# A change to a kernel

A Trainium2 kernel in Tile. Each change is traced through the code before it is run; then its result is given, and at the end why.

## The inputs

From the reference program:

~~~python
kernel_name = 'mk_adj_preln_d2_adj_512_122af1'
def setup_inputs(seed: int = 0):
    np.random.seed(seed)
    _w = jnp.asarray
    def _rec_inputs():
        import jax
        import jax.numpy as jnp
        _gk = jax.random.key(seed)
        x = -0.0002928 + 1 * jax.random.normal(jax.random.fold_in(_gk, 1), (3327, 512), jnp.float32)
        _a = jax.random.bernoulli(jax.random.fold_in(_gk, 2), 0.00480914, (3327, 3327))
        _a = jnp.logical_or(_a, jnp.swapaxes(_a, -1, -2))
        _a = jnp.logical_or(_a, jnp.eye(3327, dtype=bool))
        _af = _a.astype(jnp.float32)
        _af = _af * jax.random.uniform(jax.random.fold_in(_gk, 3), (3327, 3327), jnp.float32, 0.05, 5.41998)
        adj = _af
        return x, adj
    x, adj = _rec_inputs()
    def _L0_gnn_setup():
        import jax, jax.numpy as jnp
        import numpy as np
        N = 8192
        D = 512
        key = jax.random.key(seed)
        ks = jax.random.split(key, 6)
        s = 1.0 / np.sqrt(D)
        return {'x': jax.random.normal(ks[0], (N, D), jnp.float32), 'spatial_encoding': jax.random.normal(ks[1], (N, N), jnp.float32), 'edge_encoding': jax.random.normal(ks[2], (N, N), jnp.float32), 'Wq': jax.random.normal(ks[3], (D, D), jnp.float32) * s, 'bq': jnp.zeros((D,), jnp.float32), 'Wk': jax.random.normal(ks[4], (D, D), jnp.float32) * s, 'bk': jnp.zeros((D,), jnp.float32), 'Wv': jax.random.normal(ks[5], (D, D), jnp.float32) * s, 'bv': jnp.zeros((D,), jnp.float32)}
    _L0_gnn_all = _L0_gnn_setup()
    _L0_gnn_in = {k: v for k, v in _L0_gnn_all.items() if k in ('Wq', 'bq', 'Wk', 'bk', 'Wv', 'bv', )}
    del _L0_gnn_all
    def _L1_gnn_setup():
        import jax, jax.numpy as jnp
        import numpy as np
        N = 4096
        D_IN = 512
        D_OUT = 512
        key = jax.random.key(seed)
        k1, k2, k3 = jax.random.split(key, 3)
        X = jax.random.normal(k1, (N, D_IN), dtype=jnp.float32)
        A = jax.random.uniform(k2, (N, N), dtype=jnp.float32)
        W = jax.random.normal(k3, (D_OUT, D_IN), dtype=jnp.float32) * (1.0 / np.sqrt(D_IN))
        return {'X': X, 'A': A, 'W': W}
    _L1_gnn_all = _L1_gnn_setup()
    _L1_gnn_in = {k: v for k, v in _L1_gnn_all.items() if k in ('W', )}
    del _L1_gnn_all
    return {
        "x": x,
        "adj": adj,
        "L0_gnn_Wq": _L0_gnn_in["Wq"],
        "L0_gnn_bq": _L0_gnn_in["bq"],
        "L0_gnn_Wk": _L0_gnn_in["Wk"],
        "L0_gnn_bk": _L0_gnn_in["bk"],
        "L0_gnn_Wv": _L0_gnn_in["Wv"],
        "L0_gnn_bv": _L0_gnn_in["bv"],
        "L1_gnn_W": _L1_gnn_in["W"],
    }
~~~

## The kernel

This version passes the check below. Parts that the changes do not touch are left out, as marked.

~~~python
import itertools
import math
from contextlib import ExitStack, contextmanager
import concourse.bass as bass
import concourse.tile as tile
from concourse import mybir
from concourse.masks import make_identity
from concourse._compat import with_exitstack
F32 = mybir.dt.float32
AF = mybir.ActivationFunctionType
ALU = mybir.AluOpType
AX = mybir.AxisListType
P = 128
# ... lines 14 to 17 left out
ORDER = ("p5", "p1", "p6", "p7", "p2", "p3", "p4")
B_OF = {"p1": "B11", "p2": "B21", "p3": "B22", "p4": "T4", "p5": "T1", "p6": "T2", "p7": "T3"}
A_OF = {"p1": "A11", "p2": "A12", "p3": "S4", "p4": "A22", "p5": "S1", "p6": "S2", "p7": "S3"}
SUMS = ("S3", "S1", "S2", "S4")
HALF = 13
PAIRS = 6
# ... lines 24 to 44 left out
):
    nc = tc.nc
    NP, D = x.shape
    DC = D // P
    NT = NP // P
    scale = 1.0 / math.sqrt(D)
    E = D // 2
    arena = ctx.enter_context(tc.tile_pool(name="arena", bufs=1))
    banks = ctx.enter_context(tc.tile_pool(name="banks", bufs=1, space=bass.MemoryType.PSUM))
    def large(k, shape, name):
        return arena.tile(shape, F32, name=name, tag=f"large{k}")
    def mid(k, shape, name):
        return arena.tile(shape, F32, name=name, tag=f"mid{k}")
    def half(k, shape, name):
        return arena.tile(shape, F32, name=name, tag=f"half{k}")
    def bank(k, name):
        return banks.tile([P, BW], F32, name=name, tag=f"bank{k}")
    def ring(*slots):
        turn = itertools.cycle(slots)
# ... lines 64 to 68 left out
    def in_order(*engines):
        traced = nc.cur_bb.bb.instructions
        before = traced[-1]
        yield
        begin = next(k for k in reversed(range(len(traced))) if traced[k] is before) + 1
        last = {}
        for ins in traced[begin:]:
            if ins.engine in engines:
                if ins.engine in last:
                    tc.add_manual_dep(ins, last[ins.engine].name,
                                      mybir.DependencyInfo(mybir.DependencyClass.NoSync, mybir.DependencyReason.DATA),
                                      reason="in_order")
                last[ins.engine] = ins
    const = ctx.enter_context(tc.tile_pool(name="const", bufs=1))
    dram = ctx.enter_context(tc.tile_pool(name="dram", bufs=1, space=bass.MemoryType.DRAM))
# ... lines 84 to 105 left out
    rowd = [[dram.tile([P, D], F32, name=f"row{g}_{i}") for i in range(NT)] for g in range(3)]
    normd = {k: [dram.tile([1, 2 * 4 * P], F32, name=f"norm{m}_{k}") for m in range(2)] for k in range(4)}
    t2d = [[dram.tile([P, 4, P], F32, name=f"t2{g}_{t}") for t in range(PAIRS + 1)] for g in range(3)]
    def four_sums(o, g):
        yield nc.vector.tensor_add(o[:, 0:2], g[:, 0:4:3], g[:, 1:2].to_broadcast([P, 2, g.shape[-1]]))
        yield nc.vector.tensor_add(o[:, 2], o[:, 1], g[:, 0])
        yield nc.vector.tensor_add(o[:, 3], o[:, 2], g[:, 2])
    def four_differences(b, first=0):
        if first == 0:
            yield nc.vector.tensor_sub(b[4], b[0], b[1])
        yield nc.vector.tensor_add(b[5], b[3], b[4])
        yield nc.vector.tensor_sub(b[6], b[1], b[3])
        yield nc.vector.tensor_sub(b[7], b[2], b[5])
# ... lines 119 to 121 left out
    def norm(src, kept=None):
        st = small.tile([P, 6], F32, name="st")
        nc.vector.bn_stats(st, src)
        mv = small.tile([P, 2], F32, name="mv") if kept is None else kept
        nc.vector.bn_aggr(mv, st)
        ve = small.tile([P, 1], F32, name="ve")
        nc.vector.tensor_scalar(ve, mv[:, 1:2], EPS, None, op0=ALU.add)
        rstd = small.tile([P, 1], F32, name="rstd") if kept is None else kept[:, 1:2]
        nc.gpsimd.tensor_tensor(rstd, ve, mhalf, op=ALU.pow)
        def bias():
# ... lines 132 to 134 left out
        return rstd, bias
    PACKS = ((0, 4), (4, 3), (7, 3), (10, 3))
    TURN = (1, 2, 0, 3)
    A = {"m1": 0, "p2": 1, "p4": 2, "p5": 3, "p6": 4, "p7": 5, "p3": 6}
    B = {"m1": 0, "p2": 2, "p3": 3, "p5": 4, "p6": 5, "p7": 6, "p4": 7}
    hp = [large(k, [P, 7, 2, n * P], f"hp{k}") for k, (_, n) in enumerate(PACKS)]
    def h_of(t, product, c):
        k = next(k for k, (a, n) in enumerate(PACKS) if a <= t < a + n)
        o = (t - PACKS[k][0]) * P
        return hp[k][:, A[product], c, o : o + P]
    def psum_ring(*ks):
        turn = itertools.cycle(ks)
        return lambda name: bank(next(turn), name)
    x_bank, y_bank, z_bank, tp_bank = psum_ring(0, 1), psum_ring(2, 3), psum_ring(4, 5), psum_ring(6, 7)
    class Chain:
        before = None
        def __init__(self, product, first, more, last):
# ... lines 152 to 154 left out
            product(Z, "p5", True)
            first(3, Z, -1)
            product(X, "p2", True)
            more(0, X)
            product(Y, "p6", False)
            first(1, Y, -1)
            Chain.finish()
            product(Z, "p3", False)
            more(1, Z)
            product(Y, "p7", False)
            more(3, Y)
            def rest():
                product(Y, "p4", False)
                first(2, Y, 1)
                last()
            Chain.before = rest
# ... lines 171 to 186 left out
    for c in range(DC):
# ... lines 188 to 191 left out
        if c > 0:
            for (_, i), queue in zip(order[2 * c - 2 : 2 * c], (nc.sync, nc.scalar)):
# ... lines 194 to 198 left out
    idle = bank(5, "idle")
    for _ in range(8):
        nc.tensor.matmul(idle[:, :P], zero, zero, start=True, stop=True)
    def h_transposed(k, tp_bank=tp_bank):
        a, n = PACKS[k]
        for _, i in (o for o in order if o[0] == k):
            xt = first.pop(i) if i in first else load_x(i)
            rstd, bias = norm(xt)
            ht = n_ring([P, D], "ht")
            nc.scalar.activation(ht, xt, AF.Relu, bias=bias(), scale=rstd)
            nc.sync.dma_start(rowd[0][ROW[i]], ht)
# ... lines 210 to 219 left out
            yield
# ... lines 221 to 226 left out
    class Turned:
        def __init__(self, k):
# ... lines 229 to 231 left out
            for _, i in (o for o in order if o[0] == k):
                xt = load_x(i)
                rstd, bias = norm(xt, stats[:, :, i // HALF * n + i % HALF - a])
                ht = n_ring([P, D], "ht")
                nc.scalar.activation(ht, xt, AF.Relu, bias=bias(), scale=rstd)
                self.row = nc.sync.dma_start(rowd[0][ROW[i]], ht)
            self.stats = stats
        def turn(self):
            k, stats, n = self.k, self.stats, PACKS[self.k][1]
            pt, by_row = tp_bank("tp"), half(3, [P, P], "by_row")
            for m in range(2):
                nc.tensor.transpose(pt[: 2 * n, m * P : (m + 1) * P], stats[:, m], ident)
                rows = by_row[32 * m : 32 * m + 2 * n]
                nc.scalar.copy(rows, pt[: 2 * n, m * P : (m + 1) * P])
                nc.sync.dma_start(normd[k][m][0, : 2 * self.w].rearrange("(i p) -> i p", p=P), rows)
        def load(self):
# ... lines 248 to 250 left out
            for y, blocks in enumerate(((a11, a12), (self.other, a22))):
                c0 = ROW[y * HALF + PACKS[k][0]] * P
                xs = xT[:, c0 : c0 + w].rearrange("(z c p) e -> z p c e", z=2, p=P)
                for z, to in enumerate(blocks):
                    after(nc.sync.dma_start(to, xs[z]), self.row)
            self.norms = []
            for m in range(2):
                self.norms.append(half(m, [P, 2, BW], "norms")[:, :, :w])
                self.loaded = nc.sync.dma_start(
                    self.norms[m], normd[k][m][0:1, : 2 * w].rearrange("a (y e) -> a y e", y=2).to_broadcast([P, 2, w]))
        def parts(self):
            o, (a11, a12, a22, s1, s2, s3, s4) = self.other, (hp[self.k][:, j] for j in range(7))
            mean, by = ([e[:, y : y + 1].to_broadcast([P, 2, self.w]) for y in range(2)] for e in self.norms)
            nc.gpsimd.tensor_sub(a11, a11, mean[0])
            nc.gpsimd.tensor_sub(a12, a12, mean[0])
            def scaled(v, y):
                return nc.vector.scalar_tensor_tensor(v, v, 0.0, by[y], op0=ALU.max, op1=ALU.mult)
            yield nc.vector.tensor_sub(a22, a22, mean[1])
            yield scaled(a22, 1)
            yield nc.vector.tensor_sub(o, o, mean[1])
            yield scaled(o, 1)
            yield nc.vector.tensor_add(s1, a22, o)
            yield scaled(a11, 0)
            yield nc.vector.tensor_add(s2, s1, a11)
            yield scaled(a12, 0)
            yield nc.vector.tensor_add(s4, a12, s2)
            yield nc.vector.tensor_add(s3, a11, o)
    def project_q(k, beside=iter(()), late=0):
# ... lines 279 to 281 left out
        places = itertools.count()
        def place():
            if next(places) >= late:
                next(beside, None)
        def chain(o):
            def product(ps, name, start):
                for c in range(2):
                    nc.tensor.matmul(ps[:, :w], M[B[name]][:, c, o * P : (o + 1) * P], hp[k][:, A[name], c],
                                     start=start and c == 0, stop=c == 1, skip_group_check=True)
            def first(j, ps, sign):
                d = 2 * (j % 2) + o
                nc.scalar.activation(qs[j][:, o, :w], ps[:, :w], AF.Identity, bias=u[:, d : d + 1], scale=float(sign))
                place()
            def more(j, ps):
                nc.vector.tensor_add(qs[j][:, o, :w], qs[j][:, o, :w], ps[:, :w])
                place()
            def last():
# ... lines 299 to 305 left out
            Chain(product, first, more, last)
        for o in range(2):
            chain(o)
    ps = [bank(k, "mm") for k in range(DC)]
    begun = h_transposed(TURN[0], psum_ring(6, 7, 4, 5))
    weighed = half(12, [P, D], "weighed")
    for c in range(DC):
        if c == DC - 1:
            for _ in itertools.islice(begun, 4):
# ... lines 315 to 317 left out
        else:
            nc.vector.scalar_tensor_tensor(weighed, w_k[c // 2][:, c % 2], bq_sb[:, c : c + 1], weighed,
                                           op0=ALU.mult, op1=ALU.add)
# ... lines 321 to 323 left out
    for r in range(DC):
        for z in range(2):
            turned = -scale if r < 2 and z == 0 else scale
            nc.scalar.mul(M[2 * (r // 2) + z][:, r % 2], ps[r][:, z * E : (z + 1) * E], turned)
    nc.vector.scalar_tensor_tensor(M[4], M[0], -1.0, M[1], op0=ALU.mult, op1=ALU.subtract)
# ... lines 329 to 332 left out
    pu = bank(0, "pu")
    for r in range(DC):
        nc.tensor.matmul(pu[:, r : r + 1], weighed[:, r * P : (r + 1) * P], ones, start=True, stop=True)
    nc.vector.tensor_scalar(u, pu[:, :DC], scale, None, op0=ALU.mult)
# ... lines 337 to 344 left out
    with in_order(nc.vector.engine):
        parts = fourth.parts()
        project_q(TURN[2], parts, 4)
        for _ in parts:
# ... lines 349 to 365 left out
    def more_queries(n, qt):
        wd = Q[groups[n][0]]
        qt += [half(k, [P, 2, Q[0]], "qt")[:, :, :wd] for k in q_slots[n % 2][4:]]
        for _ in four_differences(qt):
            yield
        nc.scalar.mul(qt[0], qt[0], -1.0)
        yield
    def adjacency(s, q, t):
        wd, c = Q[s], q * Q[s]
        g = [take([P, 2, Q[0]], f"g{k}")[:, :, :wd] for k, take in enumerate(g_rings)]
# ... lines 376 to 380 left out
    class Pair:
# ... lines 382 to 386 left out
        def to(self, dst):
            return dst[self.s][self.t][:, :, self.c : self.c + self.wd]
        def sum_of_adjacency(self, m):
# ... lines 390 to 393 left out
            parts = ((0, 0), (0, 1)) if m == 0 else ((1, 1), (0, 1))
            nc.vector.tensor_add(o, *(g[k][:, y] for k, y in parts))
            for k, y in parts:
# ... lines 397 to 399 left out
            if m == 1:
                nc.sync.dma_start(self.to(sumd)[:, 0:2], self.o)
        def multiply(self, qt):
            wd, g = self.wd, self.g
            a = [g[0][:, 0], g[0][:, 1], g[1][:, 0], g[1][:, 1]]
            def product(ps, name, start):
                for k in range(2):
                    nc.tensor.matmul(ps[:, :wd], h_of(self.t, name, k), qt[B[name]][:, k], start=start and k == 0,
                                     stop=k == 1, skip_group_check=True)
            def first(n, ps, sign):
                nc.vector.scalar_tensor_tensor(a[n], a[n], 2.0, ps[:, :wd], op0=ALU.mult,
                                               op1=ALU.add if sign > 0 else ALU.subtract)
                if n == 2:
                    nc.scalar.activation(g[1], g[1], AF.Exp, **({"bias": pad} if self.t == HALF - 1 else {}))
                    nc.sync.dma_start(self.to(pd)[:, 0:2], g[1])
# ... lines 415 to 424 left out
        def s1(self):
            s1 = self.g[0][:, 1]
            nc.vector.tensor_add(s1, s1, self.g[1][:, 1])
            nc.sync.dma_start(self.to(pd)[:, 2:4], self.g[0])
        def s2(self):
            nc.vector.tensor_add(self.e[:, 1], self.g[0][:, 0], self.g[0][:, 1])
            nc.sync.dma_start(self.to(pd)[:, 4:6], self.e)
        def s4(self):
            self.last = fours[:, self.t % 2, : self.wd]
            nc.vector.tensor_add(self.last, self.e[:, 1], self.g[1][:, 0])
            nc.sync.dma_start(self.to(pd)[:, 6], self.last)
        def gather(self, m):
            if self.t == 0 and m == 0:
                Pair.acc = acc_ring([P, 2, Q[0]], "acc")[:, :, : self.wd]
            acc, new = Pair.acc, self.last if m else self.g[0][:, 1]
# ... lines 440 to 443 left out
        def total(self, m):
# ... lines 445 to 450 left out
            nc.vector.tensor_reduce(by_32[:, c0 : c0 + self.wd // 32],
                                    Pair.turned[:, m].rearrange("p (j e) -> p j e", e=32), axis=AX.X, op=ALU.add)
    pairs = {}
    fours = mid(12, [P, 2, Q[0]], "s4")
    steps = [(n, t) for n in range(len(groups)) for t in range(HALF)]
    def fetch(k):
        if k < len(steps):
            pairs[k] = Pair(*steps[k])
    def beside_of(k):
        def on(j, what, *args):
            if 0 <= j < len(steps):
                getattr(pairs[j], what)(*args)
        def difference():
            if k < len(steps) and steps[k][1] >= 6:
# ... lines 465 to 482 left out
    with in_order(*(e.engine for e in (nc.vector, nc.tensor, nc.gpsimd, nc.sync))):
        for k, (n, t) in enumerate(steps):
# ... lines 485 to 492 left out
        k = len(steps)
# ... lines 494 to 505 left out
    def place_totals():
        tiled = job_ring([P, P], "tiled")
        for k in range(P // 32):
            nc.vector.tensor_reduce(tiled[:, 32 * k : 32 * k + 32], ident.rearrange("p (a e) -> p e a", e=32), axis=AX.X, op=ALU.add)
        ps = bank(ROLE["p8"], "tot")[:, : 4 * NT]
        nc.tensor.matmul(ps, tiled, by_32, start=True, stop=True)
        ps = ps.rearrange("p (i a) -> p i a", a=4)
        for a in range(4):
            nc.scalar.copy(tot[32 * a : 32 * a + 32, :], ps[32 * a : 32 * a + 32, :, a])
    steps_of_scores = steps
    ROLE = {"p1": 0, "p6": 2, "p7": 4, "p5": 6, "p2": 7, "p3": 1, "p4": 5, "p8": 3}
    def seven():
        return {r: bank(ROLE[r], r) for r in ("p6", "p7", "p5", "p2", "p3", "p4", "p1")}
    verdict = []
    def judge():
        if N < NP:
            other = small.tile([P, 1], F32, name="other")
            nc.vector.tensor_sub(other, tot[:, NT - 2 : NT - 1], tot[:, NT - 1 :])
            nc.vector.scalar_tensor_tensor(tot[:, NT - 1 :], other, padding, tot[:, NT - 1 :], op0=ALU.mult, op1=ALU.add)
# ... lines 525 to 531 left out
        ps = bank(ROLE["p8"], "p8")
# ... lines 533 to 535 left out
        verdict.append(ps)
    def judged():
        ps, one = verdict[0], small.tile([1, 4], F32, name="one")
# ... lines 539 to 555 left out
    def prepare():
        wv_w1.append(weights(wvT))
        bvs.append(half(11, [P, D], "bv_sb"))
# ... lines 559 to 562 left out
    def prepared():
        nc.vector.reciprocal(rs, tot)
        nc.vector.tensor_scalar(dg, dg, 1.0, None, op0=ALU.add)
        nc.gpsimd.tensor_tensor(sd, dg, mh, op=ALU.pow)
        nc.scalar.mul(nsd, sd, -1.0)
    wv_w1 = []
    W, differences = [], []
    def other_weights():
        b11, b21, b22, t1, t2, t3 = blocks((11, 12, 13), "w1")
        b12, t4 = (mid(k, [P, 2, E], "w1") for k in (10, 11))
        W.extend((b11, b12, b21, b22, t1, t2, t3, t4))
# ... lines 574 to 577 left out
        differences.append(four_differences(W))
    def difference():
        next(differences[0])
    def turn_sign():
        nc.scalar.mul(W[0], W[0], -1.0)
    nsd = const.tile([P, NT], F32, name="nsd")
    parts = {}
    def view(k, j):
        if k not in parts:
            n = PACKS[k][1]
            parts[k] = large(k, [P, n, 4, Q[0]], f"part{k}")
        return parts[k][:, j]
    def turns(*views):
        turn = itertools.cycle(views)
# ... lines 592 to 597 left out
    now = [0]
    posted = []
    def post(dst, src):
        posted.append((now[0], lambda: nc.scalar.dma_start(dst, src)))
    def deliver(before):
        while posted and posted[0][0] < before:
            posted.pop(0)[1]()
    def set_up():
# ... lines 606 to 608 left out
            cts[s] = [[free.pop()[:, : H[s]] for d in range(DC)] for y in range(2)]
        cts["to"] = [free.pop() for k in range(2)]
    spare = [(mid, k) for k in range(10, 15)]
    job_ring = ring(*spare[2:], (half, 14))
    x_slots = [lambda k=k: view(2, 1).rearrange("p a w -> p (a w)")[:, k * D : (k + 1) * D] for k in range(3)]
    x_slots = itertools.cycle([*x_slots, lambda: mid(10, [P, D], "xt")])
    h_ring = ring((mid, 11))
    ts_slots = [lambda k=k: view(2, 1).rearrange("p a w -> p (a w)")[:, k * D : (k + 1) * D] for k in range(3)]
    ts_slots = itertools.cycle([*ts_slots, *(lambda k=k: mid(k, [P, D], "ts") for k in range(12, 15))])
    xr_slots = [lambda k=k: view(2, 1).rearrange("p a w -> p (a w)")[:, k * D : (k + 1) * D] for k in range(3)]
    xr_slots = itertools.cycle([*xr_slots, *(lambda f=f, k=k: f(k, [P, D], "xr") for f, k in (*spare[:3], (half, 14)))])
    out_ring = ring(*((half, k) for k in (11, 12, 13)), *spare[3:])
    xr_last = ring(*((half, k) for k in (4, 5, 6)))
    out_last = ring((half, 12), (half, 13), *spare[2:], (half, 14))
    def left(g, s, what, t):
        js = [HALF - 1] if t is None else [t, t + PAIRS]
        a = a_ring().rearrange("p a w -> p (a w)")[:, : len(js) * H[s]].rearrange("p (k w) -> p k w", k=len(js))
        diagonals = []
        for k, j in enumerate(js):
            if g == 0:
                nc.sync.dma_start(a[:, k], pd[s][j][:, E_AT[what], :])
                continue
            if what in SUMS:
                nc.sync.dma_start(a[:, k], sumd[s][j][:, SUMS.index(what), :])
                continue
            y, z = int(what[1]) - 1, int(what[2]) - 1
            r0, c0 = ROW[z * HALF + j] * P, STRIPS[s] * P + y * H[s]
            nc.sync.dma_start(a[:, k], adjT[r0 : r0 + P, c0 : c0 + H[s]])
            d = diagonal(a[:, k], r0, c0)
            if d:
                diagonals.append((a[:, k, d[0]], d[1]))
        return a.rearrange("p k (y w) -> p k y w", y=2), diagonals
    class Right:
        def __init__(self, g, r, t):
            self.g, self.r = g, r
            self.its = (HALF - 1,) if t is None else (t, t + PAIRS)
            self.n = len(self.its)
            self.t2 = t2d[g][PAIRS if t is None else t]
        def rows(self, dst, h, z):
            for k, i in enumerate(self.its):
                src = rowd[self.g][ROW[h * HALF + i]]
                nc.sync.dma_start(dst[:, k], src if z is None else src[:, z * E : (z + 1) * E])
        def load(self):
            n, r = self.n, self.r
            self.b = b_ring([P, 8, P], "b")
            self.own = self.b[:, 0 : 2 * n].rearrange("p (k z) e -> p k (z e)", k=n)
            if r in ("p5", "p6"):
                self.two = r_ring([P, 2, D], "rows")[:, :n]
                self.rows(self.two, 0, None)
            if r in ("p7", "p4"):
                self.one = r_ring([P, 2, E], "rows")[:, :n]
                if r == "p7":
                    self.rows(self.one, 1, 1)
                else:
                    nc.sync.dma_start(self.one, self.t2[:, 0 : 2 * n].rearrange("p (k z) e -> p k (z e)", k=n))
            if r != "p5":
                self.rows(self.own, *{"p1": (0, 0), "p6": (1, 1), "p7": (0, 1), "p2": (1, 0), "p3": (1, 1), "p4": (1, 0)}[r])
        def make(self):
            own, r = self.own, self.r
            if r == "p5":
                yield nc.vector.tensor_sub(own, self.two[:, :, 0:E], self.two[:, :, E:D])
            if r == "p6":
                yield nc.vector.tensor_add(own, own, self.two[:, :, 0:E])
                yield nc.vector.tensor_sub(own, own, self.two[:, :, E:D])
                post(self.t2[:, 0 : 2 * self.n], self.b[:, 0 : 2 * self.n])
            if r in ("p7", "p4"):
                yield nc.vector.tensor_sub(own, own, self.one)
            if self.n == 2:
                yield from four_differences([self.b[:, k] for k in range(8)])
# ... lines 678 to 683 stand in the diff
            for a, d in self.diagonals:
                yield nc.vector.tensor_add(a, a, d)
            if self.t is None:
                return
            self.o = o_ring3()[:, :, : Q[self.s]]
            yield from four_sums(self.o, self.a.rearrange("p k y w -> p (k y) w"))
        def multiply(self, ps):
            a, b, w = self.a, self.right.b, Q[self.s]
# ... lines 692 to 706 stand in the diff
            def region(y, z):
# ... lines 708 to 718 stand in the diff
            nc.scalar.copy(c11, p["p1"])
            nc.vector.tensor_sub(c22, p["p6"], c11)
            nc.vector.tensor_add(c21, c22, p["p7"])
            nc.vector.tensor_sub(c12, c22, p["p5"])
            nc.vector.tensor_sub(c22, c21, p["p5"])
            if self.last:
                for o, c, op in zip(self.parts(self.regions[2]), (c11, c12, c21, c22), (ALU.add, ALU.subtract, ALU.add, ALU.add)):
                    nc.vector.tensor_tensor(o, o, c, op=op)
        def rest(self, ps, names=("p2", "p3", "p4", "p8")):
            p = {k: ps[k][:, : self.width] for k in ("p2", "p3", "p4", "p8")}
            if self.last:
                for o, k in zip(self.parts(self.regions[2]), p):
                    if k in names:
# ... lines 732 to 753 stand in the diff
    class Job:
        def __init__(self, k, s, j):
            self.k, self.s, self.j = k, s, j
        def load(self):
            s, j, w = self.s, self.j, H[self.s]
            self.a, self.b = (job_ring([P, H[0]], "job")[:, :w] for _ in range(2))
            r0, c0 = ROW[self.k * HALF + j] * P, STRIPS[s] * P
            nc.sync.dma_start(self.a, sumd[s][j][:, 1 + self.k])
            nc.sync.dma_start(self.b, adjT[r0 : r0 + P, c0 : c0 + w])
            self.d = diagonal(self.b, r0, c0)
        def make(self):
            nc.vector.tensor_add(self.a, self.a, self.b)
            if self.d:
                nc.vector.tensor_add(self.a[:, self.d[0]], self.a[:, self.d[0]], self.d[1])
            post(sumd[self.s][self.j][:, 2 + self.k], self.a)
    def times_weights(i, w):
        s, y, k = where(i)
        ps = bank(ROLE["p8"], "p8")
        for d in range(DC):
            nc.tensor.matmul(ps, cts[s][y][d][:, k * P : (k + 1) * P], w[d], start=d == 0, stop=d == DC - 1)
        return ps
    xts = {}
    def attend_load(i):
        xts[i] = next(x_slots)()
        nc.scalar.dma_start(xts[i], x[i * P : (i + 1) * P])
    def attend(i):
        xt, ps = xts[i], times_weights(i, wv_w1[0])
        nc.vector.scalar_tensor_tensor(xt, ps, rs[:, i : i + 1], xt, op0=ALU.mult, op1=ALU.add)
        nc.vector.tensor_add(xt, xt, bvs[0])
# ... lines 783 to 791 stand in the diff
    AFTER = ((0, 0), (0, 2), (0, 4), (0, 6), (1, 1), (1, 3), (1, 5))
    class Temp:
        def __init__(self, *its):
            self.its = its
        def blocks(self):
            return [[cts[s][y][2 * z + c][:, k * P : (k + 1) * P] for c in range(2)]
                    for s, y, k in map(where, self.its) for z in range(2)]
        def sums(self):
            a11, a12, a21, a22 = self.blocks()
            self.o = half(14, [P, 4, 2, P], "rows")
            for k, x, y in ((1, a21, a22), (2, None, a11), (3, None, a12), (0, a11, a21)):
                for c in range(2):
                    yield nc.vector.tensor_add(self.o[:, k, c], self.o[:, {2: 1, 3: 2}[k], c] if x is None else x[c], y[c])
        def product(self, j):
            name, h, new, n, sign = PARTS[j]
            if j == 0:
                self.ps = bank(ROLE["p8"], "pw").rearrange("p (k e) -> p k e", k=2)
                self.to = [next(ts_slots)() for _ in self.its]
            left, ps = {"m1": 0, "p2": 1, "p4": 3}.get(name), self.ps[:, h]
            for c in range(2):
                a = self.o[:, {"p7": 0, "p5": 1, "p6": 2, "p3": 3}[name], c] if left is None else self.blocks()[left][c]
                nc.tensor.matmul(ps, a, W[B[name]][:, c], start=new and c == 0, stop=c == 1, skip_group_check=True)
            i = self.its[n // 2]
            to, by = self.to[n // 2][:, n % 2 * E : (n % 2 + 1) * E], (sd if sign > 0 else nsd)[:, i : i + 1]
            if name in ("p2", "p5", "p6", "p4"):
                nc.scalar.mul(to, ps, by)
            else:
                nc.vector.scalar_tensor_tensor(to, ps, by, to, op0=ALU.mult, op1=ALU.add)
            if j == len(PARTS) - 1:
                for i, ts in zip(self.its, self.to):
                    post(rowd[2][i], ts)
    xrs = {}
    def finish_load(i, z=(0, 1)):
        c0, c1 = z[0] * E, (z[-1] + 1) * E
        xrs[i] = next(xr_slots)()
        nc.scalar.dma_start(xrs[i][:, c0:c1], x1d[i][:, c0:c1])
    def last_load(i):
        xr = xr_last([P, 2, E], "xr")
        for k in range(2):
            xrs[i + k] = xr[:, k]
            nc.scalar.dma_start(xr[:, k], x1d[i + k][:, 0:E])
    def turned(i, z, spot):
        s, y, k = where(i)
        pt = bank(spot, "pt")
        for d in range(z[0] * DC // 2, (z[-1] + 1) * DC // 2):
            nc.tensor.transpose(pt[:, d * P : (d + 1) * P], cts[s][y][d][:, k * P : (k + 1) * P], ident)
        return pt
    turned_last = {}
    def turn_last(i):
        turned_last[i] = turned(i, (0,), LAST[i - 20])
    LAST = tuple(ROLE[p] for p in ("p6", "p7", "p5", "p2", "p3", "p1"))
    def finish(i, z=(0, 1), spot=None, queue=nc.scalar):
        c0, c1 = z[0] * E, (z[-1] + 1) * E
        xr = xrs[i]
        pt = turned(i, z, ROLE["p8"]) if spot is None else turned_last[i]
        o = (out_ring if spot is None else out_last)([P, D], "r")
        nc.scalar.activation(o[:, c0:c1], pt[:, c0:c1], AF.Relu, scale=sd[:, i : i + 1])
        nc.vector.tensor_add(o[:, c0:c1], o[:, c0:c1], xr[:, c0:c1])
        posted.append((now[0], lambda: queue.dma_start(out[i * P : (i + 1) * P, c0:c1], o[:, c0:c1])))
    every = (*range(PAIRS), None)
    rights = {(g, r, t): Right(g, r, t) for g in range(3) for r in ORDER for t in every}
    steps = [Step(g, r, s, t, rights[g, r, t]) for g in range(3) for r in ORDER for s in range(2) for t in every]
    between = {}
    def number_of(g, r, s, t):
        return ((g * len(ORDER) + r) * 2 + s) * len(every) + t
    def at(k, what, *args):
        between.setdefault(k, []).append((what, args))
    early = []
    for g in range(3):
        for n, r in enumerate(ORDER):
            for t, e in enumerate(every):
                k = number_of(g, n, 0, t)
                rh = rights[g, r, e]
                for what, when in ((rh.load, k - 5), (rh.make, k - 3)):
                    if when < 0:
                        early.append(what)
# ... lines 868 to 871 left out
    for n, job in enumerate(jobs):
# ... lines 873 to 875 left out
    def rows(g, k, i, *z):
        if g == 0:
            at(k - 2, attend_load, i)
            at(k, attend, i)
            at(k + 1, attended, i)
        else:
            at(k - 2, finish_load, i, *z)
            at(k, finish, i, *z)
    k = number_of(0, 5, 1, 2)
    for i in ROW:
        if steps[k].t is None:
            k += 1
        rows(0, k, i)
        k += 1
    inserted, sums_of = {}, {}
    k = number_of(1, 5, 1, 2)
    for n in range(0, NT, 2):
        if steps[k].t is None:
            k += 1
        w = Temp(*ROW[n : n + 2])
        sums_of[k] = w.sums
        for j, (later, m) in enumerate(AFTER):
            inserted.setdefault((k + later, m), []).append((w, j))
        k += 2
    within = {}
    for (n, s, t), its in {
        (5, 1, 1): (0,), (5, 1, 2): (1,), (5, 1, 3): (2,), (5, 1, 4): (3,), (5, 1, 5): (4,),
        (6, 0, 1): (5,), (6, 0, 2): (6, 14), (6, 0, 3): (15, 16), (6, 0, 4): (17, 18),
        (6, 1, 1): (19, 7), (6, 1, 2): (8, 9), (6, 1, 3): (10, 11), (6, 1, 4): (12, 13),
    }.items():
        for i, when in zip(its, (between, within)):
            if i is not None:
                k = number_of(2, n, s, t)
                at(k - 2, finish_load, i)
                when.setdefault(k, []).append((finish, (i,)))
    for t, i in enumerate(range(20, NT)):
        rows(2, number_of(2, 4, 0, t + 2), i, (1,))
    for n, i in enumerate(range(20, NT, 2)):
        at(number_of(2, 6, 1, 2) + n, last_load, i)
    for k, what in ((1, totals), (3, place_totals), (2, prepare), (6, prepared), (8, judge), (9, judged)):
        at(k, what)
    k = number_of(1, 4, 0, 0)
    at(k, other_weights)
    for n in range(4):
        at(k + 3 + n, difference)
    at(k + 8, turn_sign)
    for k in range(3):
        steps[k].load()
    for what in early:
        for _ in what() or ():
            pass
    for k in range(2):
        for _ in steps[k].sums():
            pass
    banks_of, gathers = {}, {}
    resting = []
    waiting = []
    def flow(tasks):
        for what, args in tasks:
            yield from what(*args) or (None,)
    def first_of(parts):
        while parts:
            for _ in parts[0]:
                yield
            parts.pop(0)
    def do(part, n=None):
        for _ in itertools.islice(part, n):
            pass
    def run(k):
        step, now[0] = steps[k], k
        if k + 3 < len(steps):
            steps[k + 3].load()
        if step.t == 0:
# ... lines 949 to 962 stand in the diff
            do(sums_of.pop(k)())
        for j, _ in enumerate(itertools.chain((None,), step.multiply(banks_of))):
            for w, n in inserted.get((k, j), ()):
                w.product(n)
            if j == 4 and t == PAIRS - 1 and gatherer.last:
                gatherer.first(banks_of)
            for what, args in within.get(k, ()) if j == 4 else ():
                what(*args)
            if j == 2 and k in sums_of:
                sums = sums_of.pop(k)()
                do(sums, 4)
                waiting.insert(1, sums)
            elif weighs and j > 0:
# ... lines 976 to 981 stand in the diff
                for n, names in enumerate((("p2", "p3"), ("p4", "p8"))):
                    gatherer.rest(banks_of, names)
# ... lines 984 to 998 stand in the diff
        elif resting:
            waiting.append(resting.pop(0))
            added += 1
        waiting.append(flow([(what, args) for what, args in between.get(k, ()) if "load" not in what.__name__]))
        if (k + 1, 0) not in inserted and (k + 1, 1) not in inserted:
            do(first_of(waiting))
        while len(waiting) > added:
            do(waiting.pop(0))
    with in_order(*(e.engine for e in (nc.vector, nc.tensor, nc.gpsimd, nc.scalar, nc.sync))):
        for k in range(len(steps)):
            run(k)
        deliver(len(steps))
        now[0] = len(steps)
        for n, i in enumerate(range(20, NT)):
            finish(i, (0,), LAST[n], nc.scalar if n % 2 else nc.sync)
        deliver(len(steps) + 1)
    return flags[0]
@with_exitstack
def general_kernel(
    ctx: ExitStack,
    tc: tile.TileContext,
    x: bass.AP,
    adj: bass.AP,
    adjT: bass.AP,
    wq: bass.AP,
    wk: bass.AP,
    wvT: bass.AP,
    bq: bass.AP,
    bv: bass.AP,
    w1T: bass.AP,
    out: bass.AP,
):
    nc = tc.nc
    N, D = x.shape
    DC = D // P
    NT = (N + P - 1) // P
    NB = (N + BW - 1) // BW
    TB = BW // P
    scale = 1.0 / math.sqrt(D)
    def rows(i):
        return min(P, N - i * P)
    def width(b):
        return min(BW, N - b * BW)
    def tiles_of(b):
        return range(b * TB, min(NT, (b + 1) * TB))
    def pieces(n):
        m = n - n % 16
        return [(0, m), (m, n)] if m and m < n else [(0, n)]
    def load(dst, src, n):
        for a, z in pieces(n):
            nc.sync.dma_start(dst[a:z], src[a:z])
    def store(dst, src, n):
        for a, z in pieces(n):
            nc.sync.dma_start(dst[a:z], src[a:z])
    const = ctx.enter_context(tc.tile_pool(name="const", bufs=1))
    held = ctx.enter_context(tc.tile_pool(name="held", bufs=1))
    work = ctx.enter_context(tc.tile_pool(name="work", bufs=2))
    psum = ctx.enter_context(tc.tile_pool(name="psum", bufs=2, space=bass.MemoryType.PSUM))
    dram = ctx.enter_context(tc.tile_pool(name="dram", bufs=1, space=bass.MemoryType.DRAM))
    ident = const.tile([P, P], F32, name="ident")
    make_identity(nc, ident)
    mhalf = const.tile([P, 1], F32, name="mhalf")
    nc.vector.memset(mhalf, -0.5)
    bq_sb = const.tile([P, DC], F32, name="bq_sb")
    nc.sync.dma_start(bq_sb, bq)
    qh = [held.tile([P, DC, TB * P if b < NB - 1 else len(tiles_of(b)) * P], F32, name=f"qh{b}")
          for b in range(NB)]
    def h1(i):
        b, t = divmod(i, TB)
        return qh[b][: rows(i), :, t * P : (t + 1) * P]
    x1d = [dram.tile([rows(i), D], F32, name=f"x1d{i}") for i in range(NT)]
    def layernorm(dst, src, n):
# ... lines 1071 to 1075 left out
        nc.vector.tensor_scalar(ve[:n], mv[:n, 1:2], EPS, None, op0=ALU.add)
        rstd = work.tile([P, 1], F32, name="rstd")
        nc.gpsimd.tensor_tensor(rstd[:n], ve[:n], mhalf[:n], op=ALU.pow)
        nc.vector.tensor_scalar(dst, src, mv[:n, 0:1], rstd[:n], op0=ALU.subtract, op1=ALU.mult)
    with tc.tile_pool(name="kv", bufs=1) as kv:
        hT = [kv.tile([P, DC, width(b)], F32, name=f"hT{b}") for b in range(NB)]
        v = [kv.tile([P, D], F32, name=f"v{i}") for i in range(NT)]
        with tc.tile_pool(name="proj", bufs=1) as proj:
            def load_x(i):
                xt = proj.tile([P, D], F32, name="xt", bufs=4)
                load(xt, x[i * P : i * P + rows(i)], rows(i))
# ... lines 1087 to 1111 left out
            def h_transposed(b):
                for i in tiles_of(b):
                    n, t = rows(i), i % TB
# ... lines 1115 to 1119 left out
                    nc.scalar.activation(hT[b][:, :, t * P : t * P + n], pt[:, :, :n], AF.Relu)
            def project(b):
                wd = width(b)
                for o in range(DC):
# ... lines 1124 to 1127 left out
                    nc.vector.tensor_scalar(qh[b][:, o, :wd], ps[:, :wd], u[:, o : o + 1], scale / 2,
                                            op0=ALU.add, op1=ALU.mult)
                for i in tiles_of(b):
                    n, t = rows(i), i % TB
# ... lines 1132 to 1146 left out
        def scores(i):
            n = rows(i)
# ... lines 1149 to 1151 left out
            for c in range(NB):
                wd = width(c)
                s = sp.tile([P, BW], F32, name="s")
                load(s[:n, :wd], adj[i * P : i * P + n, c * BW : c * BW + wd], n)
                ch.append(s)
            xt = work.tile([P, D], F32, name="xr")
            load(xt[:n], x[i * P : i * P + n], n)
            for c in range(NB):
                wd = width(c)
# ... lines 1161 to 1164 left out
                nc.vector.tensor_tensor_reduce(ch[c][:n, :wd], ch[c][:n, :wd], ps[:n, :wd], 2.0, LOWEST,
                                               op0=ALU.add, op1=ALU.max, accum_out=mx[:n, c : c + 1])
# ... lines 1167 to 1169 left out
            for c in range(NB):
                wd = width(c)
                nc.scalar.activation(ch[c][:n, :wd], ch[c][:n, :wd], AF.Exp, bias=nmx[:n],
# ... lines 1173 to 1178 left out
        def transposed(i, c):
            n = rows(i)
            pt = psum.tile([P, TB, P], F32, name="tp")
            sb = work.tile([P, TB, P], F32, name="pT", bufs=3)
            full = width(c) // P
            for k, j in enumerate(tiles_of(c)):
                m = rows(j)
# ... lines 1186 to 1188 left out
            if full < len(tiles_of(c)):
                m = width(c) - full * P
                cp(sb[:m, full, :n], pt[:m, full, :n])
            return sb
        def attend(i):
            n = rows(i)
# ... lines 1195 to 1197 left out
            for c in range(NB):
                now = sb
                if c + 1 < NB:
                    sb = transposed(i, c + 1)
                for k, j in enumerate(tiles_of(c)):
                    m = rows(j)
                    nc.tensor.matmul(ps[:n], now[:m, k, :n], v[j][:m], start=j == 0, stop=j == NT - 1)
            nc.vector.scalar_tensor_tensor(xt[:n], ps[:n], rs[:n], xt[:n], op0=ALU.mult, op1=ALU.add)
# ... lines 1206 to 1208 left out
            nc.scalar.activation(h1(i), y[:n].rearrange("p (c e) -> p c e", c=DC), AF.Relu)
# ... lines 1210 to 1216 left out
    with tc.tile_pool(name="conv", bufs=1) as conv:
# ... lines 1218 to 1222 left out
        def chunk(j, b, diagonal):
            m, wd = rows(j), width(b)
# ... lines 1225 to 1236 left out
        def temp(b, axt):
            for i in tiles_of(b):
                n, t = rows(i), i % TB
# ... lines 1240 to 1244 left out
        waiting = None
        for b in range(NB):
            wd = width(b)
            acc = [psum.tile([P, BW], F32, name="mm", bufs=4) for _ in range(DC)]
            for j in range(NT):
                m = rows(j)
                a = chunk(j, b, True)
                for d in range(DC):
                    nc.tensor.matmul(acc[d][:, :wd], h1(j)[:, d, :], a[:m, :wd],
# ... lines 1254 to 1261 left out
        for b in range(NB):
# ... lines 1263 to 1265 left out
            for i in its:
                xr = conv.tile([P, D], F32, name="x1", bufs=8)
                load(xr, x1d[i], rows(i))
                res.append(xr)
            for j in range(NT):
                m = rows(j)
                a = chunk(j, b, False)
                for t, i in enumerate(its):
                    n = rows(i)
# ... lines 1275 to 1279 left out
            for t, i in enumerate(its):
                n = rows(i)
                r = conv.tile([P, D], F32, name="r", bufs=4)
                nc.scalar.activation(r[:n], acc[t][:n], AF.Relu, scale=sd[i][:n])
                nc.vector.tensor_add(r[:n], r[:n], res[t][:n])
                store(out[i * P : i * P + n], r[:n], n)
def kernel(x, adj, L0_gnn_Wq, L0_gnn_bq, L0_gnn_Wk, L0_gnn_bk, L0_gnn_Wv, L0_gnn_bv, L1_gnn_W):
# ... lines 1287 to 1315 left out
    for name, a in ins.items():
        arrays[f"in_{name}_dram"] = a
        args.append(nc.dram_tensor(f"in_{name}_dram", a.shape, mybir.dt.from_np(a.dtype), kind="ExternalInput").ap())
    out = nc.dram_tensor("out_dram", ins["x"].shape, F32, kind="ExternalOutput").ap()
    with tile.TileContext(nc) as tc:
        with tc.tile_pool(name="flag", bufs=1) as flag:
            bad = flag.tile([1, 1], mybir.dt.int32, name="bad")
            x_in, xT_in, adj_in, *rest = args
            n = x.shape[0]
            with tc.If(graph_layers_kernel(tc, x_in, xT_in, *rest, out, bad, n) > 0):
                general_kernel(tc, x_in[:n], adj_in, *rest, out[:n])
    r = run_bass_kernel_spmd(nc, [arrays], core_ids=[0])
    return r.results[0]["out_dram"][:n]
~~~

## The check

Each version is built for the chip and then run in the instruction-level simulator with its race detector on. The run must end, and the outputs must be finite and agree with the reference within bounds. A version can fail by a data race, a semaphore race, a deadlock, NaN or inf, wrong values, a read of memory that it has not written, or a refusal by the build. The simulator fills memory that was never written with NaN and refuses most reads of bytes that still belong to an earlier tile. Tile gives a tile its slot at its first write; tiles of one tag take their slots in the order in which the code first writes them, while other ready work may be reordered; a deadlock over slots is found when the kernel is built.

## Change 1, to the kernel above

~~~diff
--- before.py
+++ after.py
@@ -678,6 +678,7 @@
     class Step:
         def __init__(self, g, r, s, t, right):
             self.g, self.r, self.s, self.t, self.right = g, r, s, t, right
+            self.seeded = seeded(r, s) and (g, r, s) != (2, ORDER[-1], 1)
         def load(self):
             self.a, self.diagonals = left(self.g, self.s, A_OF[self.r], self.t)
         def sums(self):
@@ -692,15 +693,20 @@
             if self.t is None:
                 for k, (y, z) in enumerate(((0, 0), (0, 1), (1, 0), (1, 1))):
                     yield nc.tensor.matmul(ps[("p2", "p3", "p4", "p8")[k]][:, :w], b[:, z], a[:, 0, y],
-                                           start=k == 3, stop=True)
+                                           start=k == 3 and not self.seeded, stop=True, skip_group_check=True)
                 return
             o, first = self.o, [("p1", 0, a[:, 0, 0])]
             seven = [("p6", 5, o[:, 2]), ("p7", 6, o[:, 0]), ("p5", 4, o[:, 1]),
                      ("p2", 2, a[:, 1, 0]), ("p3", 3, o[:, 3]), ("p4", 7, a[:, 1, 1])]
             for r, i, m in seven + first if self.t == 0 else first + seven:
-                yield nc.tensor.matmul(ps[r][:, :w], b[:, i], m, start=self.t == 0,
-                                       stop=self.t == PAIRS - 1 and r in ("p1", "p5", "p6", "p7"))
+                adds = r in ("p2", "p3", "p4") and self.seeded
+                yield nc.tensor.matmul(ps[r][:, :w], b[:, i], m, start=self.t == 0 and not adds,
+                                       stop=self.t == PAIRS - 1 and r in ("p1", "p5", "p6", "p7"), skip_group_check=True)
     flags = []
+    SEEDED = {"p6": (0, -1.0), "p7": (1, 1.0), "p2": (0, 1.0), "p3": (1, 1.0), "p4": (2, 1.0)}
+    def seeded(r, s):
+        return r in SEEDED and (r, s) != ("p6", 0)
+    INTO = {"p6": 1, "p7": 2, "p2": 0, "p3": 1, "p4": 2}
     class Gather:
         def __init__(self, r, s, last):
             ct, hw, qw = cts[s], H[s], Q[s]
@@ -708,11 +714,17 @@
                 return [ct[y][2 * z + k] for k in range(2)]
             self.r, self.last, self.place = r, last, {"p5": (1, 1), "p1": (0, 0)}.get(r)
             self.to = region(*self.place) if self.place else [cts["to"][k][:, :hw] for k in range(2)]
-            self.width = qw
+            self.width, self.seeded = qw, seeded(r, s) and not last
             self.spots = ((0, slice(0, qw)), (1, slice(0, qw)), (0, slice(qw, hw)), (1, slice(qw, hw)))
             self.regions = [region(y, z) for y in range(2) for z in range(2)]
         def parts(self, of):
             return [of[k][:, w] for k, w in self.spots]
+        def seed(self, ps, names):
+            if self.seeded:
+                j, sign = SEEDED[self.r]
+                for k, c in zip(("p2", "p3", "p4", "p8"), self.parts(self.regions[j])):
+                    if k in names:
+                        nc.scalar.mul(ps[k][:, : self.width], c, sign)
         def first(self, ps):
             p = {k: ps[k][:, : self.width] for k in ("p1", "p6", "p7", "p5")}
             c11, c12, c21, c22 = self.parts(self.to)
@@ -732,22 +744,18 @@
                         nc.vector.tensor_add(o, o, p[k])
                 return
             c11, c12, c21, c22 = self.parts(self.to)
-            nc.vector.tensor_add(c11, c11, p["p2"])
-            nc.vector.tensor_sub(c12, p["p3"], c12)
-            nc.vector.tensor_add(c21, c21, p["p4"])
-            nc.vector.tensor_add(c22, c22, p["p8"])
+            o11, o12, o21, o22 = self.parts(self.regions[INTO[self.r]]) if self.r in INTO else (c11, c12, c21, c22)
+            for k, o, c in zip(p, (o11, o12, o21, o22), (c11, c12, c21, c22)):
+                if k in names:
+                    nc.vector.tensor_tensor(o, p[k], c, op=ALU.subtract if k == "p3" else ALU.add)
         def settle(self):
             r11, r12, r21, r22 = self.regions
-            for k, to in enumerate(self.to):
-                if self.r == "p6":
-                    yield nc.vector.tensor_sub(r12[k], to, r11[k])
-                elif self.r == "p7":
-                    yield nc.vector.tensor_add(r21[k], to, r12[k])
+            for k in range(2):
+                if self.r == "p6" and not self.seeded:
+                    yield nc.vector.tensor_sub(r12[k], r12[k], r11[k])
+                if self.r == "p7":
                     yield nc.vector.tensor_sub(r12[k], r22[k], r12[k])
                     yield nc.vector.tensor_sub(r22[k], r21[k], r22[k])
-                elif not self.place and not self.last:
-                    t = {"p2": r11, "p3": r12, "p4": r21}[self.r]
-                    yield nc.vector.tensor_add(t[k], t[k], to)
     def where(i):
         s = int(i >= STRIPS[1])
         return (s, *divmod(i - STRIPS[s], HT[s]))
@@ -783,9 +791,12 @@
         post(x1d[i], xt)
         normed[i] = norm(xt)
     def attended(i):
-        h1 = h_ring([P, D], "h1")
-        nc.scalar.activation(h1, xts[i], AF.Relu, bias=normed[i][1](), scale=normed[i][0])
-        nc.scalar.dma_start(rowd[1][i], h1)
+        bias = normed[i][1]()
+        def rows():
+            h1 = h_ring([P, D], "h1")
+            nc.scalar.activation(h1, xts[i], AF.Relu, bias=bias, scale=normed[i][0])
+            nc.scalar.dma_start(rowd[1][i], h1)
+        posted.append((now[0], rows))
     normed = {}
     PARTS = (("p2", 1, True, 0, 1), ("m1", 0, True, 0, -1), ("p5", 1, False, 3, -1), ("p6", 0, False, 1, -1),
              ("p3", 1, False, 1, 1), ("p7", 0, False, 3, 1), ("p4", 0, False, 2, 1))
@@ -949,14 +960,13 @@
             banks_of.update(seven())
         if not cts:
             set_up()
-        if step.t is None:
-            banks_of["p8"] = bank(ROLE["p1"], "p8")
         t = step.t
         for what, args in between.get(k, ()):
             if "load" in what.__name__:
                 what(*args)
-        if t == PAIRS - 1:
-            gathers[step.r, step.s] = Gather(step.r, step.s, k == len(steps) - 2)
+        if t == 0:
+            gathers[step.r, step.s] = Gather(step.r, step.s, k == len(steps) - len(every))
+            gathers[step.r, step.s].seed(banks_of, ("p2", "p3", "p4"))
         gatherer = gathers.get((step.r, step.s))
         weighs = any((k, j) in inserted for j in range(7))
         if k in sums_of and not waiting:
@@ -976,6 +986,8 @@
                 do(first_of(waiting), 2)
         deliver(k)
         if t is None:
+            if not gatherer.last:
+                gatherer.rest(banks_of, ("p2", "p3", "p4"))
             do(first_of(waiting))
             if gatherer.last:
                 flags.append(nc.values_load(bad, min_val=0, max_val=1))
@@ -984,15 +996,18 @@
                     for i in range(20 + 3 * n, 23 + 3 * n):
                         turn_last(i)
             else:
-                gatherer.rest(banks_of)
+                gatherer.rest(banks_of, ("p8",))
         added = 2 + (t is None)
         waiting.append(steps[k + 2].sums() if k + 2 < len(steps) else iter(()))
         if t == PAIRS - 1 and not gatherer.last:
             do(first_of(waiting))
             gatherer.first(banks_of)
+        if t == PAIRS - 1:
+            banks_of["p8"] = bank(ROLE["p1"], "p8")
+            gatherer.seed(banks_of, ("p8",))
         if t is None and gatherer.r == "p7":
             settle = gatherer.settle()
-            resting.extend((itertools.islice(settle, 3), settle))
+            resting.extend((itertools.islice(settle, 2), settle))
             added -= 1
         elif t is None:
             waiting.append(gatherer.settle())
~~~

### Trace

1. Hunks in order.
   - `Step.__init__`: adds `seeded`.
   - `multiply`: p2/p3/p4 at t=0, and p8 in the tail, drop `start` when seeded (banks 7, 1, 5, 0).
   - `SEEDED`, `seeded()`, `INTO`: region tables.
   - `Gather`: a `seed` method in which ScalarE writes PSUM from `cts` regions.
   - `rest` and `settle`: results go straight into regions, with fewer yields.
   - `attended`: the Relu, the `h_ring` tile (mid11) and the rowd[1] store move into a closure in `posted`.
   - `run`: the Gather is made at t=0, the p8 bank tile at t=5; `rest` is split in two and the p7 `settle` is cut 2+2.

2. Do the written-bits support the seeds? A ScalarE write does not set a bit; the Trainium skill's PSUM page says a matmul without `first_mm` adds only where the bit is set, and that `first_mm` clears the whole bank. The danger is a seeded s=0 strip after a narrower starting one. p6 s=0 is unseeded and starts banks 7, 1, 5 at width Q[0]. From p6 s=1 to p4 s=1 nothing starts there, except the final strip, which is unseeded in both classes. If Q[1] is narrower than Q[0], no bit is lost. The values of `Q` are left out, but if Q[0] is the larger (it sizes every buffer) the bits cover both.

3. Is p8 covered? Bank 0 is started by p1 at t=0 of the same strip and width w, so bits [0,w) are set. `banks_of["p8"] = bank(ROLE["p1"], "p8")` now follows `gatherer.first`, which reads p1. In the last strip `first` runs at j=4, after p1 at j=1. Until `turn_last` in the last tail, other jobs use ROLE["p8"]=3, a different bank. Closed.

4. Is the algebra kept? Old: r12=P6-r11, r21=P7+r12, r12=r22-r12, r22=r21-r22, then P2, P3, P4 added to r11, r12, r21. New: the p6 s=1 seed is -r11 into region 1; p6 s=0 subtracts in `settle`; p7 is seeded from r12 into region 2; p2, p3, p4 are seeded from 0, 1, 2 into the same. Parts map c11..c22 to p2, p3, p4, p8, and `ALU.subtract if k == "p3"` gives p3-c12. The signs agree.

5. Are the seeded regions final at t=0? A strip has 7 steps and the other s lies between. p7 s=0 seeds at step 42; r12 was written at 34 and settled just after. p3 s=0 seeds at 70; the p7 s=0 settle ends soon after 48. p6 s=1 seeds at 35 from the r11 of step 27. Closed.

6. Is the last Gather chosen rightly? `k == len(steps) - len(every)` is t=0 of the last strip, seven from the end, matching the Step's exclusion. `rest` names are now honoured in the general branch, each of p2, p3, p4, p8 once. Closed.

7. Now `attended`. The schedule is `at(k - 2, attend_load, i)`, `at(k, attend, i)`, `at(k + 1, attended, i)`. The closure is posted with now = k+1 and runs in `deliver` of run k+2, since `posted[0][0] < before` needs a later step. In `run`, names containing "load" execute before the multiply loop; `deliver(k)` stands after it. So at step K the load for the tile attended at K+2 is traced before the Relu of the tile attended at K-2.

8. Can the buffers hold that? `x_slots` cycles over four: three slices of `view(2, 1)` and `mid(10, [P, D], "xt")`. With tile n attended at K, the load takes n+2, whose slot is that of n-2. The old code ran the Relu of n-2 at K-1, so four slots just sufficed. Now that Relu comes at K, after the load.

9. Real numbers, by position in ROW. k starts at number_of(0,5,1,2) = 11*7+2 = 79. Positions 0..3 go to 79..82, 83 is a tail and skipped, 4..9 go to 84..89, 90 is skipped, 10..15 go to 91..96. First trip: position 0 is attended at 79, posted at 80 and delivered in 81; position 4 loads at 82. No clash, thanks to the tail. Middle trip: position 4 is attended at 84, posted at 85 and delivered in run 86; position 8 is attended at 88, so it loads at the start of 86 into the same slice. The Relu of 4 is therefore traced after x of 8 has replaced its data: wrong rows in rowd[1].

10. Is the flow perhaps run earlier? `inserted` begins at number_of(1,5,1,2) = 177, so in steps 79..109 `do(first_of(waiting))` drains all at the end of each step. `attended(4)` thus runs in step 85 with now = 85, and `deliver(85)` has passed already. Nothing rescues it.

11. The fourth slot is a real tile of tag mid10, with `bufs=1`. It serves positions 3, 7, 11, 15, 19 and 23. Position 7: attended 87, delivered 89, and position 11 loads at 90, which is fine. Position 11: attended 92, posted 93, delivered in run 94. Position 15: attended 96, loaded at the start of run 94 by `nc.scalar.dma_start(xts[i], ...)`. This load is the first write of the new mid10 tile and needs the release of position 11's tile. That release waits for the Relu traced later in run 94, on ScalarE.

12. May the scheduler move the Relu ahead? The loop runs under `in_order` with `nc.scalar` included, which chains every Activation instruction to the one traced before it. The scalar-queue DMA of position 15 precedes that Relu, so the Relu cannot go before the DMA, and the DMA cannot get its slot before the Relu: a cycle on every schedule.

13. Other lifetimes of `attended`: rstd of i and of i+1 now overlap, and the bufs of `small` are left out, so nothing is concluded. `h_ring` with its single mid11 slot is allocated, written and stored inside one closure, and closes. The p7 settle still yields four, two per part.

14. Weighing. The PSUM seeding, the riskiest-looking part, holds up. The postponed Relu breaks the four-slot x rotation. On the view slices that would give wrong values in a run, but the mid10 cycle is met when slots are given out at build time, before anything runs. The forecast is a deadlock found by the build, with wrong values behind it.

Verdict before the run: it deadlocks (chance of passing: 4 in 100).

### Result

The version deadlocked.

~~~text
DeadlockException: Deadlock detected!
Tile xt_5874 (needed by I-5875, InstDMACopy from kernel.py::786) is waiting for a slot of tag 'mid10' of pool 'arena' (bufs=1); all of that tag's slots are held by xt_5729.
Tile job_6004 (needed by I-6006, InstDMACopy from kernel.py::769) is waiting for a slot of tag 'mid13' of pool 'arena' (bufs=1); all of that tag's slots are held by job_5758.
If the tiles on a line above must be live at the same time, raise bufs= for their tag or give some of them another tag.
  line 1335, in kernel: with tile.TileContext(nc) as tc:
~~~

## Trying a fix

Steps 8, 11 and 12 found it: `xt_5874`, the mid10 load, needs the slot of `xt_5729`, whose `Relu` is chained behind that load. The mid13 line, `job_6004` behind `job_5758`, is likely its consequence through a blocked scalar-queue store. The postponed `Relu` must precede the fourth-next load.

~~~diff
--- before.py
+++ after.py
@@ -889,5 +889,5 @@
             at(k - 2, attend_load, i)
             at(k, attend, i)
-            at(k + 1, attended, i)
+            at(k, attended, i)
         else:
             at(k - 2, finish_load, i, *z)
~~~

Posting at k lets `deliver` trace the `Relu` in run k+1, while the tile four positions on loads at k+2 or later. Position 11 is then read in run 93 and position 15 loads in 94; the view slices gain the same order. `attend` still precedes `attended` in one flow, so `normed[i]` exists, and the lifetime of `rstd` shrinks. The job wait should vanish with the cycle. The remaining risk is a separate fault in the seeded PSUM sums that the build failure hid. Chance of passing: 86 in 100.

The patched version passed the check.

The run confirms that posting at k removes the cycle; the patched version was not run on a chip. The patch cures the fault: the `Relu` stays in the posted closure, now traced before the reusing load. It gives up the postponement of the `Relu`: before the change the `Relu` was traced at the end of run k+1, and `deliver` now traces it earlier in that same run. It also gives up the one step between `attend` and `bias`. Issuing `attend_load` one step later would be another place, untested.

## Why change 1 failed

The deciding rule: a tile gets its slot only after every access to the tile that held the slot before it, so no such access may be chained behind the first write of the new tile. With a single-slot tag that is the tile just before it. That comes from Tile's release of a tile after all its accessors and from the chain that `in_order` adds on the scalar engine. Before the change `attended` issued its `Relu` at once, in the step before the load.

On a chip. The build stops while the instructions are being ordered, so no program exists and nothing reaches a chip.

The trace in hindsight. The forecast was right, by the true cause. Steps 11 and 12 decided it: the mid10 rotation and the scalar chain. Step 13 is false in "still yields four": the old p7 `settle` yielded three per part, six in all, and the new one yields two per part, four in all. Step 2 rested on the left-out `Q`, taking Q[0] as the larger. The patched version keeps the seeding, which supports steps 2 to 6 in the simulator. The overwritten view slices of step 9 were not run; the patched version does not have that fault, because its `Relu` precedes the load.

To carry over. When an instruction is moved into a deferred queue, recount for each ring buffer it reads whether the next load into that slot is now traced first, and check the tiles that must wait for a slot, those of single-slot tags first, against any chain that fixes the order on that engine.
